# Attention query split cut into half-width pieces with earlier query loads, ScalarE loop reordered, and extra semaphore increments before output-projection DMAs

A Trainium2 kernel in raw Bass, reviewed for correctness before it was run.

## The reference

~~~python
import numpy as np
import jax
import jax.numpy as jnp
def _softmax(x, axis=-1):
    return jax.nn.softmax(x, axis=axis)
def _gelu(x):
    return jax.nn.gelu(x, approximate=True)
def _silu(x):
    return jax.nn.silu(x)
def _sigmoid(x):
    return jax.nn.sigmoid(x)
def _layernorm(x, axis=-1, eps=1e-05):
    m = jnp.mean(x, axis=axis, keepdims=True)
    v = jnp.var(x, axis=axis, keepdims=True)
    return (x - m) / jnp.sqrt(v + eps)
def _scatter_add(tgt, idx, src, axis=0):
    return tgt.at[idx].add(src)
def _segment_sum(src, seg, n):
    return jax.ops.segment_sum(src, seg, n)
kernel_name = 'mk_xattn_ffn_d1_seqx_r4_b41011'
def setup_inputs(seed: int=0):
    np.random.seed(seed)
    _w = jnp.asarray
    def _rec_inputs():
        import jax
        import jax.numpy as jnp
        _rk = jax.random.key(seed)
        x = -0.0005207 + 1.001 * jax.random.normal(jax.random.fold_in(_rk, 1), (16, 100, 1024), jnp.float32)
        _lenS = 100 - jax.random.randint(jax.random.fold_in(_rk, 7), (16,), 0, max(1, 100 // 4) + 1, jnp.int32)
        _lenS2 = 361 - jax.random.randint(jax.random.fold_in(_rk, 8), (16,), 0, max(1, 361 // 4) + 1, jnp.int32)
        _ctx_4096P = jax.random.normal(jax.random.fold_in(_rk, 11), (16, 16, 1024), jnp.float32)
        _ctx_4096c = jax.random.dirichlet(jax.random.fold_in(_rk, 511), 0.3 * jnp.ones((16,), jnp.float32), (16, 361))
        _ctx_4096t = jnp.einsum('bsk,bkd->bsd', _ctx_4096c, _ctx_4096P)
        _ctx_4096t = _ctx_4096t * jax.lax.rsqrt(jnp.mean(jnp.square(_ctx_4096t)) + 1e-12) * 0.953939
        ctx_4096 = -0.00010331 + 0.999899 * (_ctx_4096t + 0.3 * jax.random.normal(jax.random.fold_in(_rk, 611), (16, 361, 1024), jnp.float32))
        return (x, ctx_4096)
    x, ctx_4096 = _rec_inputs()
    def _L0_xattn_setup():
        import jax, jax.numpy as jnp
        import numpy as np
        import math
        HIDDEN = 1024
        N_HEADS = 32
        HEAD_DIM = 128
        N_KV_HEADS = 4
        N_GROUPS = N_HEADS // N_KV_HEADS
        key = jax.random.key(seed)
        ks = jax.random.split(key, 6)
        B, NL, S = (8, 64, 1024)
        latents = jax.random.normal(ks[0], (B, NL, HIDDEN), dtype=jnp.float32)
        context = jax.random.normal(ks[1], (B, S, HIDDEN), dtype=jnp.float32)
        scale = 1.0 / math.sqrt(HIDDEN)
        Wq = jax.random.normal(ks[2], (HIDDEN, N_HEADS * HEAD_DIM), dtype=jnp.float32) * scale
        Wk = jax.random.normal(ks[3], (HIDDEN, N_KV_HEADS * HEAD_DIM), dtype=jnp.float32) * scale
        Wv = jax.random.normal(ks[4], (HIDDEN, N_KV_HEADS * HEAD_DIM), dtype=jnp.float32) * scale
        Wo = jax.random.normal(ks[5], (N_HEADS * HEAD_DIM, HIDDEN), dtype=jnp.float32) * scale
        return {'latents': latents, 'context': context, 'Wq': Wq, 'Wk': Wk, 'Wv': Wv, 'Wo': Wo}
    _L0_xattn_all = _L0_xattn_setup()
    _L0_xattn_in = {k: v for k, v in _L0_xattn_all.items() if k in ('Wq', 'Wk', 'Wv', 'Wo')}
    del _L0_xattn_all
    def _L0_ffn_setup():
        import jax, jax.numpy as jnp
        import numpy as np
        DIM = 1024
        INTER = 3584
        SPARSITY = 64
        RANK = 16
        key = jax.random.key(seed)
        ks = jax.random.split(key, 5)
        B, T = (64, 1)
        x = jax.random.normal(ks[0], (B, T, DIM), dtype=jnp.float32)
        c1_w = jax.random.normal(ks[1], (RANK, DIM), dtype=jnp.float32) * (1.0 / np.sqrt(DIM))
        c2_w = jax.random.normal(ks[2], (INTER, RANK), dtype=jnp.float32) * (1.0 / np.sqrt(RANK))
        w1 = jax.random.normal(ks[3], (INTER, DIM), dtype=jnp.float32) * (1.0 / np.sqrt(DIM))
        w2t = jax.random.normal(ks[4], (INTER, DIM), dtype=jnp.float32) * (1.0 / np.sqrt(INTER))
        return {'x': x, 'c1_w': c1_w, 'c2_w': c2_w, 'w1': w1, 'w2t': w2t}
    _L0_ffn_all = _L0_ffn_setup()
    _L0_ffn_in = {k: v for k, v in _L0_ffn_all.items() if k in ('c1_w', 'c2_w', 'w1', 'w2t')}
    del _L0_ffn_all
    return {'x': x, 'ctx_4096': ctx_4096, 'L0_xattn_Wq': _L0_xattn_in['Wq'], 'L0_xattn_Wk': _L0_xattn_in['Wk'], 'L0_xattn_Wv': _L0_xattn_in['Wv'], 'L0_xattn_Wo': _L0_xattn_in['Wo'], 'L0_ffn_c1_w': _L0_ffn_in['c1_w'], 'L0_ffn_c2_w': _L0_ffn_in['c2_w'], 'L0_ffn_w1': _L0_ffn_in['w1'], 'L0_ffn_w2t': _L0_ffn_in['w2t']}
def reference(x, ctx_4096, L0_xattn_Wq, L0_xattn_Wk, L0_xattn_Wv, L0_xattn_Wo, L0_ffn_c1_w, L0_ffn_c2_w, L0_ffn_w1, L0_ffn_w2t):
    import jax
    import jax.numpy as jnp
    def _L0_xattn_ref(latents, context, Wq, Wk, Wv, Wo):
        import jax, jax.numpy as jnp
        import numpy as np
        import math
        HIDDEN = 1024
        N_HEADS = 32
        HEAD_DIM = 128
        N_KV_HEADS = 4
        N_GROUPS = N_HEADS // N_KV_HEADS
        b, q_len, _ = latents.shape
        kv_len = q_len + context.shape[1]
        hidden_states = jnp.concatenate([context, latents], axis=1)
        q = (latents @ Wq).reshape(b, q_len, N_KV_HEADS, N_GROUPS, HEAD_DIM)
        k = (hidden_states @ Wk).reshape(b, kv_len, N_KV_HEADS, HEAD_DIM)
        v = (hidden_states @ Wv).reshape(b, kv_len, N_KV_HEADS, HEAD_DIM)
        scale = 1.0 / math.sqrt(HEAD_DIM)
        scores = jnp.einsum('bqhgd,bkhd->bhgqk', q, k) * scale
        attn = jax.nn.softmax(scores.astype(jnp.float32), axis=-1).astype(q.dtype)
        out = jnp.einsum('bhgqk,bkhd->bqhgd', attn, v)
        out = out.reshape(b, q_len, N_HEADS * HEAD_DIM)
        return out @ Wo
    def _L0_ffn_ref(x, c1_w, c2_w, w1, w2t):
        import jax, jax.numpy as jnp
        import numpy as np
        DIM = 1024
        INTER = 3584
        SPARSITY = 64
        RANK = 16
        B, T, M = x.shape
        xf = x.reshape(B * T, M)
        inter = xf @ c1_w.T @ c2_w.T
        n_blocks = INTER // SPARSITY
        blk = inter.reshape(B * T, n_blocks, SPARSITY)
        idx = jnp.argmax(blk, axis=-1) + jnp.arange(0, INTER, SPARSITY)
        w1_g = w1[idx]
        w2_g = w2t[idx]
        h = jax.nn.relu(jnp.einsum('bkm,bm->bk', w1_g, xf))
        out = jnp.einsum('bk,bkm->bm', h, w2_g)
        return out.reshape(B, T, M)
    x = x + _L0_xattn_ref(_layernorm(x, axis=-1), ctx_4096, L0_xattn_Wq, L0_xattn_Wk, L0_xattn_Wv, L0_xattn_Wo)
    x = x + _L0_ffn_ref(_layernorm(x, axis=-1), L0_ffn_c1_w, L0_ffn_c2_w, L0_ffn_w1, L0_ffn_w2t)
    return x
_drawn_inputs = setup_inputs
def setup_inputs(seed=0):
    import zlib
    import numpy as np
    out = dict(_drawn_inputs(seed))
    spreads = {}
    factors = {}
    for name, (base, spread) in spreads.items():
        noise = np.random.default_rng([zlib.crc32(name.encode()), seed]).standard_normal(out[name].shape)
        drawn = base * np.exp(spread * noise) if base else spread * noise
        out[name] = jnp.asarray(drawn.astype(out[name].dtype))
    for name, factor in factors.items():
        out[name] = (out[name] * factor).astype(out[name].dtype)
    return out
~~~

## The kernel before

This version passed the check below.

Parts that the change does not touch are left out, as marked.

~~~python
from contextlib import ExitStack
import concourse.bass as bass
from concourse import mybir
ALU = mybir.AluOpType
ACT = mybir.ActivationFunctionType
AX = mybir.AxisListType
F32 = mybir.dt.float32
F32R = mybir.dt.float32r
BF16 = mybir.dt.bfloat16
P = 128
EPS = 1e-5
PAIRS = ((0, 0), (0, 1), (1, 0))
def product(pe, out, left, right, chunks):
    for c in range(chunks):
        for a, b in PAIRS:
            last = pe.matmul(out, left(a, c), right(b, c),
                             start=(c == 0 and (a, b) == PAIRS[0]),
                             stop=(c == chunks - 1 and (a, b) == PAIRS[-1]))
    return last
def make_identity(nc, ident, ident_bf, made):
    with nc.Block() as block:
        @block.gpsimd
# ... lines 23 to 29 left out
def split_kv_weights(nc, sem, sources, wkv):
# ... lines 31 to 33 left out
    with ExitStack() as mem:
        raw = mem.enter_context(nc.sbuf_tensor("kvw_raw", [P, 2, chunks, width], F32))
# ... lines 36 to 41 left out
        def _(act):
            for w in range(2):
                act.wait_ge(landed[w], 16)
                act.activation(wkv[:, w, 0], raw[:, w], ACT.Copy).then_inc(high, 1)
        @block.vector
        def _(dve):
            for w in range(2):
                dve.wait_ge(high, w + 1)
                dve.tensor_tensor(wkv[:, w, 1], raw[:, w], wkv[:, w, 0].bitcast(F32),
                                  ALU.subtract).then_inc(low, 1)
def normalise(nc, sem, name, source, xt, ident):
    batches, rows, hidden = source.shape
# ... lines 54 to 58 left out
    high, low = sem(name + "_high"), sem(name + "_low")
    waited = sem(name + "_waited")
    STEPS = 7
    with ExitStack() as mem:
        def sb(n, shape, dt=F32):
            return mem.enter_context(nc.sbuf_tensor(f"{name}_{n}", shape, dt))
# ... lines 65 to 69 left out
        turned_ps = [mem.enter_context(nc.psum_tensor(f"{name}_ps{i}", [P, chunks, P], F32)) for i in range(2)]
        block = mem.enter_context(nc.Block())
        @block.sync
        def _(sp):
            for b in range(2):
                sp.dma_start(raw[b][:rows, :], source[b]).then_inc(landed[b], 16)
            with sp.Fori(0, batches // 2 - 1) as i:
                for b in range(2):
                    sp.wait_ge(used, 2 * i + b + 1)
                    sp.dma_start(raw[b][:rows, :],
                                 source[bass.ds(2 * i + b + 2, 1)].rearrange("a r n -> (a r) n")).then_inc(landed[b], 16)
        @block.vector
        def _(dve):
            def norm(k, p):
# ... lines 84 to 89 left out
                dve.wait_ge(step, STEPS * b + 1)
                dve.sem_inc(waited, 1)
                dve.bn_aggr(m[:rows, :], s[:rows, :, :]).then_inc(step, 1)
                dve.wait_ge(step, STEPS * b + 2)
# ... lines 94 to 97 left out
                dve.scalar_tensor_tensor(out=v[:rows, 3:4], in0=v[:rows, 2:3], scalar=v[:rows, 2:3],
                                         in1=v[:rows, 0:1], op0=ALU.mult, op1=ALU.mult).then_inc(step, 1)
                dve.wait_ge(step, STEPS * b + 5)
                dve.tensor_scalar(v[:rows, 4:5], v[:rows, 3:4], -0.5, 1.5, ALU.mult, ALU.add).then_inc(step, 1)
                dve.wait_ge(step, STEPS * b + 6)
                dve.tensor_tensor(v[:rows, 5:6], v[:rows, 2:3], v[:rows, 4:5], ALU.mult).then_inc(step, 1)
                dve.wait_ge(step, STEPS * b + 7)
                dve.tensor_scalar(xn[p][:rows, :], raw[p][:rows, :], m[:rows, 0:1], v[:rows, 5:6],
                                  ALU.subtract, ALU.mult).then_inc(ready, 1)
            def low_part(b, p):
                dve.wait_ge(high, b + 1)
                at = slice(b * rows, b * rows + rows) if isinstance(b, int) else bass.ds(b * rows, rows)
                dve.tensor_tensor(xt[:, 1, :, at], turned_ps[p][:, :, :rows], xt[:, 0, :, at].bitcast(F32),
                                  ALU.subtract).then_inc(low, 1)
            norm(0, 0)
            with dve.Fori(0, batches // 2 - 1) as i:
# ... lines 114 to 126 left out
        def _(act):
# ... lines 128 to 130 left out
            def high_part(b, p):
                act.wait_ge(turned, b + 1)
                at = slice(b * rows, b * rows + rows) if isinstance(b, int) else bass.ds(b * rows, rows)
                act.activation(xt[:, 0, :, at], turned_ps[p][:, :, :rows], ACT.Copy).then_inc(high, 1)
            root(0, 0)
            with act.Fori(0, batches // 2 - 1) as i:
# ... lines 137 to 157 left out
def project_queries(nc, sem, wq, xt, q_dram, xt_dram, scale, batches, rows):
# ... lines 159 to 168 left out
    with ExitStack() as mem:
        def sb(n, shape, dt=F32):
            return mem.enter_context(nc.sbuf_tensor(n, shape, dt))
# ... lines 172 to 174 left out
        acc = mem.enter_context(nc.psum_tensor("q_acc", [P, 2, tiles, 512], F32))
# ... lines 176 to 179 left out
        def _(sp):
            def load(h, p):
                at = slice(h * P, (h + 1) * P) if isinstance(h, int) else bass.ds(h * P, P)
                sp.dma_start(raw[p][:, :, :], wq_v[:, :, at]).then_inc(landed[p], 16)
            def store(h, p):
                sp.wait_ge(out_act, 2 * h + 2 + 4)
# ... lines 186 to 190 left out
            for part in range(2):
                sp.dma_start(xt_dram[part], xt[:, part].bitcast(F32)).then_inc(saved, 16)
            with sp.Fori(0, heads // 2 - 1) as i:
                for p in range(2):
# ... lines 195 to 209 left out
        def _(act):
            def split(k, p):
                act.wait_ge(landed[p], 16 * (k + 1))
                act.activation(w[p][:, 0], raw[p][:, :, :], ACT.Copy).then_inc(high, 1)
            def evacuate(k, p):
                h = 2 * k + p
# ... lines 216 to 230 left out
        def _(dve):
            def split(k, p):
                dve.wait_ge(high, 2 * k + p + 1)
                dve.tensor_tensor(w[p][:, 1], raw[p][:, :, :], w[p][:, 0].bitcast(F32),
                                  ALU.subtract).then_inc(low, 1)
            def evacuate(k, p):
                h = 2 * k + p
                dve.wait_ge(stage_free[p], 16 * (k + 1))
                for t in (1, 3):
                    dve.wait_ge(summed, tiles * h + t + 1)
                    dve.tensor_scalar(stage[p][:, t * width:(t + 1) * width], acc[:, p, t, :width], scale, None,
                                      ALU.mult).then_inc(out_dve, 1)
            split(0, 0)
            split(0, 1)
# ... lines 245 to 251 left out
        def _(pe):
            with pe.Fori(0, heads // 2) as i:
                for p in range(2):
                    h = 2 * i + p
                    pe.wait_ge(low, h + 1)
                    for t in range(tiles):
                        pe.wait_ge(out_act if t % 2 == 0 else out_dve, 2 * h + t // 2 + 1)
                        product(pe, acc[:, p, t, :width], lambda a, c: w[p][:, a, c, :],
                                lambda a, c: xt[:, a, c, t * width:(t + 1) * width], chunks).then_inc(summed, 1)
def attend(nc, sem, ctx, xt_dram, q_dram, wkv, o_dram, ident):
# ... lines 262 to 270 left out
    NC = len(kv_chunks)
# ... lines 272 to 276 left out
    NT = len(tiles)
    N = groups * NT
    first_o = chunks + groups + NC
    U = first_o + 2 * groups
    SB, TB, JB, RB, LAG = 3, 2, 3, 4, 3
# ... lines 282 to 289 left out
    o_free = [sem(f"o_free{i}") for i in range(2)]
    cleared, waited = sem("attend_cleared"), sem("attend_waited")
    with ExitStack() as mem:
        def sb(n, shape, dt=F32):
            return mem.enter_context(nc.sbuf_tensor(n, shape, dt))
# ... lines 295 to 306 left out
        scores = mem.enter_context(nc.psum_tensor("scores", [P, SB, 512], F32))
        turned = mem.enter_context(nc.psum_tensor("turned", [P, TB, 512], F32))
        shared = mem.enter_context(nc.psum_tensor("shared", [P, JB, 512], F32))
        block = mem.enter_context(nc.Block())
        q_v = q_dram.rearrange("b d (g h) r -> g b d (h r)", g=groups)
        o_v = o_dram.rearrange("(g h) d (b r) -> g b d h r", g=groups, b=batches)
        def shared_bank(u):
            if u < chunks:
                return shared[:, u % JB, :keys_ctx]
            if u < chunks + groups:
                return shared[:, u % JB, :kvp]
            n = kv_chunks[u - chunks - groups][1]
            return shared[:n, u % JB, :]
        def shared_part(u, part, dt):
            if u < chunks:
                return hst[:, part, u, :keys_ctx].bitcast(dt)
            if u < chunks + groups:
                return kt[:, part, u - chunks, :].bitcast(dt)
            k = u - chunks - groups
            return v[:kv_chunks[k][1], part, k, :].bitcast(dt)
        def turned_tile(i, n):
            return turned[:, i % TB, :NC * tile].rearrange("p (k n) -> p k n", k=NC)[:, :, :n]
        @block.sync
        def _(sp):
            def load_ctx(b):
                rows_b = ctx[bass.ds(b, 1)].rearrange("a r n -> (a r) n")
                sp.dma_start(ctx_raw[:, :full, :],
                             rows_b[:full * P, :].rearrange("(c p) n -> p c n", p=P)).then_inc(ctx_landed, 16)
                sp.dma_start(ctx_raw[:keys_ctx - full * P, full, :], rows_b[full * P:, :]).then_inc(ctx_landed, 16)
            def load_q(b, g):
                sp.dma_start(q_raw[g % 2][:, :],
                             q_v[g, bass.ds(b, 1)].rearrange("a d n -> (a d) n")).then_inc(q_landed[g % 2], 16)
            def batch(b, last):
                sp.wait_ge(shared_free, U * b + JB)
                for part in range(2):
                    sp.dma_start(hst[:, part, :, keys_ctx:kv].bitcast(F32),
                                 xt_dram[part, :, :, bass.ds(b * rows, rows)]).then_inc(lat_landed, 16)
                load_q(b, 0)
                load_q(b, 1)
                if not last:
                    sp.wait_ge(shared_full, U * b + chunks)
                    load_ctx(b + 1)
                for g in range(groups):
                    sp.wait_ge(shared_free, U * b + first_o + 2 * g + 2 + JB)
                    sp.dma_start(o_v[g, bass.ds(b, 1)].rearrange("a d h r -> (a d) h r"),
                                 o[g % 2][:, :].rearrange("p (h r) -> p h r", h=per)).then_inc(o_free[g % 2], 16)
                    if g + 2 < groups:
                        sp.wait_ge(q_split, groups * b + g + 1)
                        load_q(b, g + 2)
            load_ctx(0)
            with sp.Fori(0, batches - 1) as b:
                batch(b, False)
            batch(batches - 1, True)
            for p in range(2):
                sp.wait_ge(o_free[p], 16 * (1 + groups // 2 * batches))
        @block.gpsimd
        def _(pool):
            pool.memset(hst[:, :, :, kv:].bitcast(F32), 0.0).then_inc(cleared, 1)
            pool.memset(probs[:, :, :], 0.0).then_inc(cleared, 1)
            pool.sem_inc(shared_free, JB)
            pool.sem_inc(o_free[0], 16)
            pool.sem_inc(o_free[1], 16)
            def split_q(b, g):
                pool.wait_ge(q_landed[g % 2], 16 * (groups // 2 * b + g // 2 + 1))
                if g >= 2:
                    pool.wait_ge(s_full, N * b + NT * (g - 1))
                pool.sem_inc(waited, 1)
                pool.tensor_copy(q[g % 2][:, 0, :], q_raw[g % 2][:, :]).then_inc(q_high, 1)
                pool.wait_ge(q_high, groups * b + g + 1)
                pool.tensor_tensor(q[g % 2][:, 1, :], q_raw[g % 2][:, :], q[g % 2][:, 0, :].bitcast(F32),
                                   ALU.subtract).then_inc(q_split, 1)
            with pool.Fori(0, batches) as b:
                split_q(b, 0)
                split_q(b, 1)
                for i in range(N):
                    g, t = divmod(i, NT)
                    n = tiles[t][1]
                    pool.wait_ge(inverted, N * b + i + 1)
                    pool.sem_inc(waited, 1)
                    pool.tensor_scalar(probs[:n, i % RB, :kv], probs[:n, i % RB, :kv], inverse[:n, i % RB:i % RB + 1],
                                       1.0, ALU.mult, ALU.mult).then_inc(scaled, 1)
                    if t == 2 and 1 <= g and g + 1 < groups:
                        split_q(b, g + 1)
        @block.tensor
        def _(pe):
            pe.wait_ge(cleared, 2)
            with pe.Fori(0, batches) as b:
                def take(u):
                    pe.wait_ge(shared_free, U * b + u + 1)
                    return shared[:, u % JB]
                pe.wait_ge(ctx_landed, 32 * (b + 1))
                for c in range(chunks):
                    bank = take(c)
                    for r, (a, n) in enumerate(row_chunks):
                        last = pe.transpose(bank[:, a:a + n], ctx_raw[:n, r, c * P:(c + 1) * P], ident[:n, :n])
                    last.then_inc(shared_full, 1)
                pe.wait_ge(lat_landed, 32 * (b + 1))
                pe.wait_ge(shared_free, U * b + chunks + JB)
                for g in range(groups):
                    bank = take(chunks + g)
                    product(pe, bank[:, :kvp], lambda a, c: wkv[:, 0, a, c, g * P:(g + 1) * P],
                            lambda a, c: hst[:, a, c, :], chunks).then_inc(shared_full, 1)
                for k, (at, n) in enumerate(kv_chunks):
                    bank = take(chunks + groups + k)
                    product(pe, bank[:n, :], lambda a, c: hst[:, a, c, at:at + n],
                            lambda a, c: wkv[:, 1, a, c, :], chunks).then_inc(shared_full, 1)
                def score(i):
                    g, t = divmod(i, NT)
                    at, n = tiles[t]
                    if t == 0:
                        pe.wait_ge(q_split, groups * b + g + 1)
                    if i >= SB:
                        pe.wait_ge(exped, N * b + i - SB + 1)
                    product(pe, scores[:n, i % SB, :kvp], lambda a, c: q[g % 2][:, a, at:at + n],
                            lambda a, c: kt[:, a, g, :], 1).then_inc(s_full, 1)
                def turn(i):
                    t = i % NT
                    n = tiles[t][1]
                    pe.wait_ge(scaled, N * b + i + 1)
                    if i >= TB:
                        pe.wait_ge(pt_low, N * b + i - TB + 1)
                    for k in range(NC):
                        last = pe.transpose(turned[:, i % TB, k * tile:k * tile + n],
                                            probs[:n, i % RB, k * P:(k + 1) * P], ident[:n, :n])
                    last.then_inc(pt_full, 1)
                def weigh(g, h):
                    pe.wait_ge(pt_low, N * b + NT * g + half_at[h])
                    bank = take(first_o + 2 * g + h)
                    for k, (at, n) in enumerate(kv_chunks):
                        for a, c in PAIRS:
                            last = pe.matmul(bank[:, :half], v[:n, a, k, g * P:(g + 1) * P],
                                             pt[:n, c, k, h * half:(h + 1) * half],
                                             start=(k == 0 and (a, c) == PAIRS[0]),
                                             stop=(k == NC - 1 and (a, c) == PAIRS[-1]))
                    last.then_inc(shared_full, 1)
                pe.wait_ge(shared_free, U * b + first_o + JB)
                for i in range(N + LAG + 2):
                    if i < N:
                        score(i)
                    j = i - LAG
                    if 0 <= j < N:
                        turn(j)
                    for g in range(groups):
                        for h in range(2):
                            if j == NT * g + half_at[h] + 1:
                                weigh(g, h)
        @block.scalar
        def _(act):
            with act.Fori(0, batches) as b:
                for u in range(first_o):
                    act.wait_ge(shared_full, U * b + u + 1)
                    act.activation(shared_part(u, 0, F32R), shared_bank(u), ACT.Copy).then_inc(shared_high, 1)
                for i in range(N + LAG):
                    if i < N:
                        n = tiles[i % NT][1]
                        act.wait_ge(s_max, N * b + i + 1)
                        if i >= RB:
                            act.wait_ge(pt_full, N * b + i - RB + 1)
                        act.activation(probs[:n, i % RB, :kv], scores[:n, i % SB, :kv], ACT.Exp,
                                       bias=negmax[:n, i % RB:i % RB + 1],
                                       accum_out=total[:n, i % RB:i % RB + 1]).then_inc(exped, 1)
                    j = i - LAG
                    if j >= 0:
                        at, n = tiles[j % NT]
                        act.wait_ge(pt_full, N * b + j + 1)
                        act.activation(pt[:, 0, :, at:at + n], turned_tile(j, n), ACT.Copy).then_inc(pt_high, 1)
        @block.vector
        def _(dve):
            with dve.Fori(0, batches) as b:
                for u in range(first_o):
                    dve.wait_ge(shared_high, first_o * b + u + 1)
                    dve.tensor_tensor(shared_part(u, 1, F32R), shared_bank(u), shared_part(u, 0, F32),
                                      ALU.subtract).then_inc(shared_free, 1)
                for i in range(N + LAG + 4):
                    if i < N:
                        n = tiles[i % NT][1]
                        dve.wait_ge(s_full, N * b + i + 1)
                        if i >= RB:
                            dve.wait_ge(exped, N * b + i - RB + 1)
                        dve.tensor_reduce(negmax[:n, i % RB:i % RB + 1], scores[:n, i % SB, :kv], AX.X, ALU.max,
                                          negate=True).then_inc(s_max, 1)
                    if 1 <= i < N + 1:
                        j = i - 1
                        n = tiles[j % NT][1]
                        dve.wait_ge(exped, N * b + j + 1)
                        if j >= RB:
                            dve.wait_ge(scaled, N * b + j - RB + 1)
                        dve.reciprocal(inverse[:n, j % RB:j % RB + 1],
                                       total[:n, j % RB:j % RB + 1]).then_inc(inverted, 1)
                    j = i - LAG
                    if 0 <= j < N:
                        at, n = tiles[j % NT]
                        dve.wait_ge(pt_high, N * b + j + 1)
                        dve.tensor_tensor(pt[:, 1, :, at:at + n], turned_tile(j, n),
                                          pt[:, 0, :, at:at + n].bitcast(F32), ALU.subtract).then_inc(pt_low, 1)
                    for g in range(groups):
                        for h in range(2):
                            if j == NT * g + half_at[h] + 2:
                                dve.wait_ge(shared_full, U * b + first_o + 2 * g + h + 1)
                                dve.wait_ge(o_free[g % 2], 16 * (groups // 2 * b + g // 2 + 1))
                                dve.tensor_copy(o[g % 2][:, h * half:(h + 1) * half],
                                                shared[:, (first_o + 2 * g + h) % JB, :half]).then_inc(shared_free, 1)
def gate_weights(nc, sem, c1, c2, x1t, c1t, c2t, z, ident):
    rank, hidden = c1.shape
# ... lines 511 to 518 left out
    with ExitStack() as mem:
        c1_raw = mem.enter_context(nc.sbuf_tensor("c1_raw", [P, hidden], F32))
        c2_raw = mem.enter_context(nc.sbuf_tensor("c2_raw", [P, blocks, P], F32))
        banks = mem.enter_context(nc.psum_tensor("gate_banks", [P, 8, 512], F32))
# ... lines 523 to 552 left out
        def _(act):
            for h in range(2):
                act.wait_ge(full, h + 1)
                act.activation(c1t[:, 0, 4 * h:4 * h + 4, :], banks[:, h, :].rearrange("p (c n) -> p c n", c=4),
                               ACT.Copy).then_inc(high, 1)
        @block.vector
        def _(dve):
            for h in range(2):
                dve.wait_ge(high, h + 1)
                dve.tensor_tensor(c1t[:, 1, 4 * h:4 * h + 4, :], banks[:, h, :].rearrange("p (c n) -> p c n", c=4),
                                  c1t[:, 0, 4 * h:4 * h + 4, :].bitcast(F32), ALU.subtract).then_inc(done, 1)
            for r in range(rounds):
                dve.wait_ge(full, 3 + r)
# ... lines 566 to 570 left out
def hidden_layer(nc, sem, w1, x1t, c2t, z, h_dram, ident, ident_bf, sparsity):
# ... lines 572 to 585 left out
    stored = [sem(f"h_stored{i}") for i in range(2)]
    waited = sem("gate_waited")
    STEPS = 8
    with ExitStack() as mem:
        def sb(n, shape, dt=F32):
            return mem.enter_context(nc.sbuf_tensor("hid_" + n, shape, dt))
# ... lines 592 to 601 left out
        gate = mem.enter_context(nc.psum_tensor("gate", [P, 2, 512], F32))
        turn = mem.enter_context(nc.psum_tensor("turn", [P, 2, 512], F32))
        acc = mem.enter_context(nc.psum_tensor("hid_acc", [P, tiles, 512], F32))
# ... lines 605 to 643 left out
        def _(pe):
# ... lines 645 to 651 left out
            def gates(j, s):
                lo, n = parts[s]
                pe.sem_inc(waited, 1)
                for k in range(n):
                    last = pe.matmul(gate[:, k // 4, (k % 4) * P:(k % 4 + 1) * P],
# ... lines 657 to 700 left out
        def _(act):
            def high_part(j, p, s):
                act.wait_ge(turned, 2 * j + s + 1)
                act.activation(w[p][:, 0, 4 * s:4 * s + 4, :], turn[:, s, :].rearrange("q (c n) -> q c n", c=4),
                               ACT.Copy).then_inc(high, 1)
            def mask_part(j, s):
                lo, n = parts[s]
                a, e = lo * P, min((lo + n) * P, tokens)
                act.wait_ge(mask_turned, 2 * j + s + 1)
                act.wait_ge(h_out, tiles * (j + 1))
                act.activation(mask_t[:, a:e], turn[:, s, :].bitcast(BF16)[:, :e - a], ACT.Copy).then_inc(mask_out, 1)
            def body(i, p, more):
                j = 2 * i + p
# ... lines 714 to 723 left out
        def _(dve):
            def low_part(j, p, s):
                dve.wait_ge(high, 2 * j + s + 1)
                dve.tensor_tensor(w[p][:, 1, 4 * s:4 * s + 4, :], turn[:, s, :].rearrange("q (c n) -> q c n", c=4),
                                  w[p][:, 0, 4 * s:4 * s + 4, :].bitcast(F32), ALU.subtract).then_inc(low, 1)
            def pick(j, p, s):
                lo, n = parts[s]
# ... lines 731 to 734 left out
                dve.wait_ge(gated, 2 * j + s + 1)
                dve.tensor_reduce(top[:, at], values, AX.X, ALU.max).then_inc(step, 1)
                dve.wait_ge(step, k + 1)
                dve.tensor_tensor(equal[:, at, :], values, spread(top[:, at], g), ALU.is_equal).then_inc(compared, 1)
                dve.wait_ge(compared, 2 * j + s + 1)
                dve.tensor_tensor(equal[:, at, :], equal[:, at, :],
                                  key_bf[:, :].rearrange("q (a c) -> q a c", a=1).to_broadcast([P, g, sparsity]),
                                  ALU.mult).then_inc(step, 1)
                dve.wait_ge(step, k + 2)
                dve.tensor_reduce(lead[:, at], equal[:, at, :], AX.X, ALU.max).then_inc(step, 1)
                dve.wait_ge(step, k + 3)
                dve.tensor_tensor(mask[p][:, at, :], equal[:, at, :], spread(lead[:, at], g),
# ... lines 747 to 751 left out
            def evacuate(i, p, t):
                j = 2 * i + p
                dve.wait_ge(summed, tiles * (j + 1) + t + 1)
                if t == 0:
                    dve.wait_ge(mask_out, 2 * j + 4)
                    dve.wait_ge(stored[p], 16 * (i + 1))
                at = slice(t * width, (t + 1) * width)
                dve.scalar_tensor_tensor(out=h[p][:, at], in0=acc[:, t, :width], scalar=0.0, in1=mask_t[:, at],
                                         op0=ALU.max, op1=ALU.mult).then_inc(h_out, 1)
            def body(i, p, more):
                j = 2 * i + p
# ... lines 763 to 775 left out
            pick(0, 0, 0)
            pick(0, 0, 1)
            over_blocks(dve, body)
def project_out(nc, sem, name, left, weights, residual, out):
    chunks, _, tokens = left.shape
    cols = 512
    halves = weights.shape[1] // cols
    per = 4
    quads = chunks // per
    whole = tokens // P
    tail = tokens - whole * P
    tiles = whole + 1
    w_landed = [sem(f"{name}_w_landed{i}") for i in range(2)]
    l_landed = [sem(f"{name}_l_landed{i}") for i in range(2)]
    r_landed = [sem(f"{name}_r_landed{i}") for i in range(2)]
    stored = [sem(f"{name}_stored{i}") for i in range(2)]
    w_high, w_low = sem(name + "_w_high"), sem(name + "_w_low")
    l_high, l_low = sem(name + "_l_high"), sem(name + "_l_low")
    used, added = sem(name + "_used"), sem(name + "_added")
    assert whole % 2 == 0
    with ExitStack() as mem:
        def sb(n, shape, dt=F32):
            return mem.enter_context(nc.sbuf_tensor(f"{name}_{n}", shape, dt))
        w_raw = [sb(f"w_raw{i}", [P, per, cols]) for i in range(2)]
        w = sb("w", [P, 2, chunks, cols], F32R)
        l_raw = [sb(f"l_raw{i}", [P, per, P]) for i in range(2)]
        l = [sb(f"l{i}", [P, 2, per, P], F32R) for i in range(2)]
        res = [sb(f"res{i}", [P, cols]) for i in range(2)]
        y = [sb(f"y{i}", [P, cols]) for i in range(2)]
        acc = [mem.enter_context(nc.psum_tensor(f"{name}_acc{i}", [P, cols], F32)) for i in range(2)]
        block = mem.enter_context(nc.Block())
        left_v = left.rearrange("(q k) d t -> q d k t", k=per)
        w_v = weights.rearrange("(q k p) n -> q p k n", k=per, p=P)
        def over_tiles(eng, h, body):
            base = h * tiles
            body(0, base // 2, base % 2, P)
            with eng.Fori(0, (whole - 2) // 2) as i:
                for s in (1, 2):
                    body(2 * i + s, i + (base + s) // 2, (base + s) % 2, P)
            for last in (whole - 1, whole):
                body(last, (base + last) // 2, (base + last) % 2, P if last < whole else tail)
        @block.sync
        def _(sp):
            def rows_of(tt, h, rows):
                return bass.ds(tt * P, rows), slice(h * cols, (h + 1) * cols)
            def store(tt, h, i, p, rows):
                sp.wait_ge(added, 2 * i + p + 1 + 2)
                sp.dma_start(out[rows_of(tt, h, rows)], y[p][:rows, :]).then_inc(stored[p], 16)
            for h in range(halves):
                def tile_loads(tt, i, p, rows):
                    n = 2 * i + p
                    sp.dma_start(res[p][:rows, :], residual[rows_of(tt, h, rows)]).then_inc(r_landed[p], 16)
                    for m in range(quads):
                        if isinstance(tt, int) and tt == 0:
                            sp.wait_ge(w_low, h * quads + m + 1)
                            sp.dma_start(w_raw[(h * quads + m) % 2][:, :, :],
                                         w_v[m, :, :, h * cols:(h + 1) * cols]).then_inc(w_landed[(h * quads + m) % 2], 16)
                        sp.wait_ge(l_low, n * quads + m + 1)
                        sp.dma_start(l_raw[(p * quads + m) % 2][:, :, :rows],
                                     left_v[m][:, :, bass.ds(tt * P, rows)]).then_inc(l_landed[(p * quads + m) % 2], 16)
                        if m == 3 and not (isinstance(i, int) and n == 0):
                            if isinstance(tt, int) and tt == 0:
                                store(whole, h - 1, i + p - 1, 1 - p, tail)
                            else:
                                store(tt - 1, h, i + p - 1, 1 - p, P)
                over_tiles(sp, h, tile_loads)
            store(whole, halves - 1, (halves * tiles - 1) // 2, (halves * tiles - 1) % 2, tail)
            for p in range(2):
                sp.wait_ge(stored[p], 16 * (1 + halves * tiles // 2))
        @block.gpsimd
        def _(pool):
            pool.sem_inc(w_low, 2)
            pool.sem_inc(l_low, 2)
            pool.sem_inc(used, 2)
            pool.sem_inc(added, 2)
            pool.sem_inc(stored[0], 16)
            pool.sem_inc(stored[1], 16)
        @block.scalar
        def _(act):
            for h in range(halves):
                def high_parts(tt, i, p, rows):
                    n = 2 * i + p
                    for m in range(quads):
                        j = p * quads + m
                        if isinstance(tt, int) and tt == 0:
                            g = h * quads + m
                            act.wait_ge(w_landed[g % 2], 16 * (g // 2 + 1))
                            if h:
                                act.wait_ge(used, 2 + ((tiles - 1) * quads + m + 1) + (h - 1) * tiles * quads)
                            act.activation(w[:, 0, m * per:(m + 1) * per], w_raw[g % 2][:, :, :],
                                           ACT.Copy).then_inc(w_high, 1)
                        act.wait_ge(l_landed[j % 2], 16 * (i * quads + j // 2 + 1))
                        act.wait_ge(used, n * quads + m + 1)
                        act.activation(l[j % 2][:, 0, :, :rows], l_raw[j % 2][:, :, :rows],
                                       ACT.Copy).then_inc(l_high, 1)
                over_tiles(act, h, high_parts)
        @block.vector
        def _(dve):
            def add(i, p, rows):
                dve.wait_ge(used, 2 + quads * (2 * i + p + 1))
                dve.wait_ge(r_landed[p], 16 * (i + 1))
                dve.wait_ge(stored[p], 16 * (i + 1))
                dve.tensor_tensor(y[p][:rows, :], acc[p][:rows, :], res[p][:rows, :], ALU.add).then_inc(added, 1)
            for h in range(halves):
                def low_parts(tt, i, p, rows):
                    n = 2 * i + p
                    for m in range(quads):
                        j = p * quads + m
                        if isinstance(tt, int) and tt == 0:
                            g = h * quads + m
                            dve.wait_ge(w_high, g + 1)
                            dve.tensor_tensor(w[:, 1, m * per:(m + 1) * per], w_raw[g % 2][:, :, :],
                                              w[:, 0, m * per:(m + 1) * per].bitcast(F32),
                                              ALU.subtract).then_inc(w_low, 1)
                        dve.wait_ge(l_high, n * quads + m + 1)
                        dve.tensor_tensor(l[j % 2][:, 1, :, :rows], l_raw[j % 2][:, :, :rows],
                                          l[j % 2][:, 0, :, :rows].bitcast(F32), ALU.subtract).then_inc(l_low, 1)
                        if m == 1 and not (isinstance(n, int) and n == 0):
                            before = tail if isinstance(tt, int) and tt == 0 else P
# ... lines 895 to 898 left out
        def _(pe):
            for h in range(halves):
                def sums(tt, i, p, rows):
                    n = 2 * i + p
                    pe.wait_ge(added, n + 1)
                    for m in range(quads):
                        j = p * quads + m
# ... lines 906 to 908 left out
                        for k in range(per):
                            for a, c in PAIRS:
                                last = pe.matmul(acc[p][:rows, :], l[j % 2][:, a, k, :rows], w[:, c, m * per + k, :],
                                                 start=(m == 0 and k == 0 and (a, c) == PAIRS[0]),
                                                 stop=(m == quads - 1 and k == per - 1 and (a, c) == PAIRS[-1]))
                        last.then_inc(used, 1)
                over_tiles(pe, h, sums)
def cross_attention_and_sparse_ffn(nc, x, ctx, wq, wk, wv, wo, c1, c2, w1, w2t, out):
# ... lines 917 to 926 left out
    def scratch(name, shape, dt=F32):
        return nc.dram_tensor(name, shape, dt).ap()
    with ExitStack() as ctx_all:
        def sem(name):
            return ctx_all.enter_context(nc.semaphore(name))
        def sb(mem, name, shape, dt=F32):
            return mem.enter_context(nc.sbuf_tensor(name, shape, dt))
# ... lines 934 to 962 left out
_INS = ['x', 'ctx_4096', 'L0_xattn_Wq', 'L0_xattn_Wk', 'L0_xattn_Wv', 'L0_xattn_Wo',
        'L0_ffn_c1_w', 'L0_ffn_c2_w', 'L0_ffn_w1', 'L0_ffn_w2t']
def kernel(**inputs):
# ... lines 966 to 971 left out
    for name in _INS:
        a = _np.ascontiguousarray(inputs[name])
        arrays[f"in_{name}_dram"] = a
        args.append(nc.dram_tensor(f"in_{name}_dram", a.shape, _mybir.dt.from_np(a.dtype), kind="ExternalInput").ap())
    shape = inputs['x'].shape
    args.append(nc.dram_tensor("out_0_dram", shape, _mybir.dt.from_np(_np.dtype('float32')), kind="ExternalOutput").ap())
# ... lines 978 to 981 left out
~~~

## The change

The change spreads the GpSimd work of splitting a query group into high and low float32r parts over four score tiles, in half-width pieces, so that it no longer delays the probability scaling in one lump. Groups 2 and 3 of the queries are now loaded as soon as their raw buffers are free, ahead of the output stores. ScalarE evacuates the transposed probabilities before the next exponential, so VectorE and TensorE get them sooner. In the output projection the sync engine passes each of two waits in a separate `sem_inc(waited, 1)` before it issues the DMA.

~~~diff
--- before.py
+++ after.py
@@ -345,15 +345,15 @@
                 load_q(b, 1)
                 if not last:
                     sp.wait_ge(shared_full, U * b + chunks)
                     load_ctx(b + 1)
+                for g in range(2, groups):
+                    sp.wait_ge(q_split, 2 * (groups * b + g - 1))
+                    load_q(b, g)
                 for g in range(groups):
                     sp.wait_ge(shared_free, U * b + first_o + 2 * g + 2 + JB)
                     sp.dma_start(o_v[g, bass.ds(b, 1)].rearrange("a d h r -> (a d) h r"),
                                  o[g % 2][:, :].rearrange("p (h r) -> p h r", h=per)).then_inc(o_free[g % 2], 16)
-                    if g + 2 < groups:
-                        sp.wait_ge(q_split, groups * b + g + 1)
-                        load_q(b, g + 2)
             load_ctx(0)
             with sp.Fori(0, batches - 1) as b:
                 batch(b, False)
             batch(batches - 1, True)
@@ -365,29 +365,36 @@
             pool.memset(probs[:, :, :], 0.0).then_inc(cleared, 1)
             pool.sem_inc(shared_free, JB)
             pool.sem_inc(o_free[0], 16)
             pool.sem_inc(o_free[1], 16)
-            def split_q(b, g):
-                pool.wait_ge(q_landed[g % 2], 16 * (groups // 2 * b + g // 2 + 1))
-                if g >= 2:
-                    pool.wait_ge(s_full, N * b + NT * (g - 1))
-                pool.sem_inc(waited, 1)
-                pool.tensor_copy(q[g % 2][:, 0, :], q_raw[g % 2][:, :]).then_inc(q_high, 1)
-                pool.wait_ge(q_high, groups * b + g + 1)
-                pool.tensor_tensor(q[g % 2][:, 1, :], q_raw[g % 2][:, :], q[g % 2][:, 0, :].bitcast(F32),
-                                   ALU.subtract).then_inc(q_split, 1)
+            def split_q(b, g, part, h):
+                at = slice(h * half, (h + 1) * half)
+                if part == 0 and h == 0:
+                    pool.wait_ge(q_landed[g % 2], 16 * (groups // 2 * b + g // 2 + 1))
+                    if g >= 2:
+                        pool.wait_ge(s_full, N * b + NT * (g - 1))
+                    pool.sem_inc(waited, 1)
+                if part == 0:
+                    pool.tensor_scalar(q[g % 2][:, 0, at], q_raw[g % 2][:, at], 1.0, 1.0,
+                                       ALU.mult, ALU.mult).then_inc(q_high, 1)
+                else:
+                    pool.wait_ge(q_high, 2 * (groups * b + g) + h + 1)
+                    pool.tensor_tensor(q[g % 2][:, 1, at], q_raw[g % 2][:, at], q[g % 2][:, 0, at].bitcast(F32),
+                                       ALU.subtract).then_inc(q_split, 1)
             with pool.Fori(0, batches) as b:
-                split_q(b, 0)
-                split_q(b, 1)
+                for g in range(2):
+                    for h in range(2):
+                        for part in range(2):
+                            split_q(b, g, part, h)
                 for i in range(N):
                     g, t = divmod(i, NT)
                     n = tiles[t][1]
                     pool.wait_ge(inverted, N * b + i + 1)
                     pool.sem_inc(waited, 1)
                     pool.tensor_scalar(probs[:n, i % RB, :kv], probs[:n, i % RB, :kv], inverse[:n, i % RB:i % RB + 1],
                                        1.0, ALU.mult, ALU.mult).then_inc(scaled, 1)
-                    if t == 2 and 1 <= g and g + 1 < groups:
-                        split_q(b, g + 1)
+                    if 1 <= g and g + 1 < groups and 0 <= t - 1 < 4:
+                        split_q(b, g + 1, (t - 1) % 2, (t - 1) // 2)
         @block.tensor
         def _(pe):
             pe.wait_ge(cleared, 2)
             with pe.Fori(0, batches) as b:
@@ -413,9 +420,9 @@
                 def score(i):
                     g, t = divmod(i, NT)
                     at, n = tiles[t]
                     if t == 0:
-                        pe.wait_ge(q_split, groups * b + g + 1)
+                        pe.wait_ge(q_split, 2 * (groups * b + g + 1))
                     if i >= SB:
                         pe.wait_ge(exped, N * b + i - SB + 1)
                     product(pe, scores[:n, i % SB, :kvp], lambda a, c: q[g % 2][:, a, at:at + n],
                             lambda a, c: kt[:, a, g, :], 1).then_inc(s_full, 1)
@@ -456,21 +463,21 @@
                 for u in range(first_o):
                     act.wait_ge(shared_full, U * b + u + 1)
                     act.activation(shared_part(u, 0, F32R), shared_bank(u), ACT.Copy).then_inc(shared_high, 1)
                 for i in range(N + LAG):
+                    j = i - LAG
+                    if j >= 0:
+                        at, n = tiles[j % NT]
+                        act.wait_ge(pt_full, N * b + j + 1)
+                        act.activation(pt[:, 0, :, at:at + n], turned_tile(j, n), ACT.Copy).then_inc(pt_high, 1)
                     if i < N:
                         n = tiles[i % NT][1]
                         act.wait_ge(s_max, N * b + i + 1)
                         if i >= RB:
                             act.wait_ge(pt_full, N * b + i - RB + 1)
                         act.activation(probs[:n, i % RB, :kv], scores[:n, i % SB, :kv], ACT.Exp,
                                        bias=negmax[:n, i % RB:i % RB + 1],
                                        accum_out=total[:n, i % RB:i % RB + 1]).then_inc(exped, 1)
-                    j = i - LAG
-                    if j >= 0:
-                        at, n = tiles[j % NT]
-                        act.wait_ge(pt_full, N * b + j + 1)
-                        act.activation(pt[:, 0, :, at:at + n], turned_tile(j, n), ACT.Copy).then_inc(pt_high, 1)
         @block.vector
         def _(dve):
             with dve.Fori(0, batches) as b:
                 for u in range(first_o):
@@ -790,9 +797,9 @@
     r_landed = [sem(f"{name}_r_landed{i}") for i in range(2)]
     stored = [sem(f"{name}_stored{i}") for i in range(2)]
     w_high, w_low = sem(name + "_w_high"), sem(name + "_w_low")
     l_high, l_low = sem(name + "_l_high"), sem(name + "_l_low")
-    used, added = sem(name + "_used"), sem(name + "_added")
+    used, added, waited = sem(name + "_used"), sem(name + "_added"), sem(name + "_waited")
     assert whole % 2 == 0
     with ExitStack() as mem:
         def sb(n, shape, dt=F32):
             return mem.enter_context(nc.sbuf_tensor(f"{name}_{n}", shape, dt))
@@ -819,8 +826,9 @@
             def rows_of(tt, h, rows):
                 return bass.ds(tt * P, rows), slice(h * cols, (h + 1) * cols)
             def store(tt, h, i, p, rows):
                 sp.wait_ge(added, 2 * i + p + 1 + 2)
+                sp.sem_inc(waited, 1)
                 sp.dma_start(out[rows_of(tt, h, rows)], y[p][:rows, :]).then_inc(stored[p], 16)
             for h in range(halves):
                 def tile_loads(tt, i, p, rows):
                     n = 2 * i + p
@@ -830,8 +838,9 @@
                             sp.wait_ge(w_low, h * quads + m + 1)
                             sp.dma_start(w_raw[(h * quads + m) % 2][:, :, :],
                                          w_v[m, :, :, h * cols:(h + 1) * cols]).then_inc(w_landed[(h * quads + m) % 2], 16)
                         sp.wait_ge(l_low, n * quads + m + 1)
+                        sp.sem_inc(waited, 1)
                         sp.dma_start(l_raw[(p * quads + m) % 2][:, :, :rows],
                                      left_v[m][:, :, bass.ds(tt * P, rows)]).then_inc(l_landed[(p * quads + m) % 2], 16)
                         if m == 3 and not (isinstance(i, int) and n == 0):
                             if isinstance(tt, int) and tt == 0:
~~~

## The check

The check is the build for the chip, then a run in the instruction-level simulator with its race detector on. The run must end, and the outputs must be finite and agree with the reference within bounds. The ways it can end:

A. it passes
B. a data race: two accesses to the same memory (SBUF, PSUM or DRAM) that nothing orders, a PSUM bank conflict among them
C. a semaphore race: a wait that different increments can meet, or an increment or clear that is not ordered with a wait and can change what the wait sees
D. deadlock or hang: instructions wait on each other for ever, whether the build finds the cycle, the simulator stops, or the run times out
E. NaN or inf turns up in an output or on the way
F. wrong values: finite, but they differ from the reference by more than the check allows
G. a read of memory that was never written or still holds another tile's data, or an access out of bounds
H. the build refuses the kernel: no space, an operand or instruction that the hardware rules do not allow, or a check of the builder such as low-precision accumulation
I. the chip stops the program with an error

## The review, before the run

Sizes used: `groups`=4, `chunks`=8, `NC`=4, so `first_o`=16 and `U`=24. Each group has 8·100=800 query columns and `half`=400. Tiles of at most 128 columns give `NT`≥7; the tight case `NT`=7, `N`=28 is used below.

**q_split and q_high counts.** Each group now adds 2 to each semaphore, all from GpSimd.
- TensorE waits `2 * (groups * b + g + 1)`, which is both halves of group g.
- The low part waits `2 * (groups * b + g) + h + 1`. Pieces run h0-high, h0-low, h1-high, h1-low, both at batch start and at t=1..4, so the count names the right piece.
- Reaching `q_split` covers the high parts too, because each low part waited on its own `q_high`.

**q_raw reuse.** The load of group 2 waits for 2·(4b+1), and group 3 for 2·(4b+2). By then every read of that buffer by groups 0 and 1 is complete.
- GpSimd has already passed its previous `q_landed` wait, so no two loads fill the same count.
- The next batch's loads follow `shared_free` ≥ U·b+JB. That reaches back through the output matmuls and scores to the last split.

**q reuse.** The wait `s_full` ≥ N·b+NT·(g-1) stands only in the first piece. The other three pieces follow it on the same engine, so they are ordered after group g-2's scores. The half slices are disjoint and cover all 800 columns.

**ScalarE order, the place that deserves the least trust.** In iteration i the copy of tile i-3 now precedes the exponential of tile i.
- The copy needs `turn(i-3)`, which sits after `score(i)` on TensorE.
- `score(i)` needs exp(i-3). `turn(i-3)` needs scaled(i-3), from GpSimd behind the reciprocal of VectorE iteration i-2, and low(i-5), also from iteration i-2.
- exp(i) needs max(i), which needs only score(i) and earlier exponentials.
- VectorE's reciprocal(i-1) needs exp(i-1), from ScalarE's previous iteration. low(i-3) needs the copy of this iteration.
- Every edge goes to an earlier iteration or forward within this one, so no cycle forms.

**Late split.** With `NT`=7, group g's last piece runs after GpSimd's scale of tile 7g-3, while `score(7g)` waits for it. That scale needs reciprocal(7g-3) in VectorE iteration 7g-2, which needs nothing from `score(7g)`. The split formerly ran two tiles earlier, but the present place still has no cycle.

**SP order.** The two moved waits need only the splits at the start of GpSimd's batch, which depend on the first two loads. They cannot hold the stores that feed `o_free`.

**Buffers behind the ScalarE swap.**
- `probs[i % RB]` still waits for turn(i-4), now implied by the copy's stronger wait.
- `turned` is rewritten only after `pt_low`.
- `scores` is rewritten only after `exped`.
- A `pt` overwrite follows the `pt_full` of a turn issued after the matching `weigh`. For half 1, `weigh` comes after tile 7(g+1)+1, and the first overlapping copy is tile 7(g+1)+3.
- `n` and `at` are set again before each use.

**PSUM banks.** TensorE, ScalarE and VectorE are handed each bank by the same semaphores as before.

**tensor_scalar for tensor_copy.** x·1.0·1.0 is exact, and the output dtype is still float32r, so the split into high and low is unchanged. GpSimd already runs `tensor_scalar` on `probs` and writes float32r through `tensor_tensor`. A refusal of this combination is the main build risk.

**project_out.** `waited` is incremented by SP alone and never waited on. The wait still blocks the in-order sequencer ahead of the DMA. Counts stay in the low hundreds, and two more semaphores should fit. A name clash looks unlikely, since `normalise` and `project_out` already both appear to build their semaphore names from `name`.

Chances: A 89%, B 2%, C 2%, D 2%, E 0.5%, F 1%, G 0.5%, H 2.5%, I 0.5%.

Forecast: A

## The result

The version passed the check.

## An earlier try

An earlier version of this change deadlocked:

~~~text
DeadlockException: Deadlock detected!
simulate(): machine quiescent with 7 timeline(s) still parked — deadlock:
  core 0 I-1096: parked on SemWait { wait: SyncWait { sync_type: semaphore, id: 127, ant_name: Some("q_landed0"), wait_mode: sem_ge_reg, wait_value: None, wait_reg: Some("Pool_tmp_1092") }, receive_overhead_ns: 8 }
  core 0 I-1677: parked on SemWait { wait: SyncWait { sync_type: semaphore, id: 138, ant_name: Some("scaled"), wait_mode: sem_ge_reg, wait_value: None, wait_reg: Some("PE_tmp_1670") }, receive_overhead_ns: 12 }
  core 0 I-2142: parked on SemWait { wait: SyncWait { sync_type: semaphore, id: 139, ant_name: Some("pt_full"), wait_mode: sem_ge_reg, wait_value: None, wait_reg: Some("Activation_tmp_2122") }, receive_overhead_ns: 8 }
  core 0 I-2144: parked on DeviceAcquire { device: Engine { engine: Activation, component: WAIT_STAGE }, role: OTHER, parts: DeviceParts { mask: 65535, mode: 0 } }
  core 0 I-2461: parked on SemWait { wait: SyncWait { sync_type: semaphore, id: 140, ant_name: Some("pt_high"), wait_mode: sem_ge_reg, wait_value: None, wait_reg: Some("DVE_tmp_2409") }, receive_overhead_ns: 7 }
[cut]
~~~

From that version to this one:

~~~diff
--- before.py
+++ after.py
@@ -340,25 +340,25 @@
                 sp.wait_ge(shared_free, U * b + JB)
                 for part in range(2):
                     sp.dma_start(hst[:, part, :, keys_ctx:kv].bitcast(F32),
                                  xt_dram[part, :, :, bass.ds(b * rows, rows)]).then_inc(lat_landed, 16)
                 load_q(b, 0)
                 load_q(b, 1)
                 if not last:
                     sp.wait_ge(shared_full, U * b + chunks)
                     load_ctx(b + 1)
+                for g in range(2, groups):
+                    sp.wait_ge(q_split, 2 * (groups * b + g - 1))
+                    load_q(b, g)
                 for g in range(groups):
                     sp.wait_ge(shared_free, U * b + first_o + 2 * g + 2 + JB)
                     sp.dma_start(o_v[g, bass.ds(b, 1)].rearrange("a d h r -> (a d) h r"),
                                  o[g % 2][:, :].rearrange("p (h r) -> p h r", h=per)).then_inc(o_free[g % 2], 16)
-                    if g + 2 < groups:
-                        sp.wait_ge(q_split, 2 * (groups * b + g + 1))
-                        load_q(b, g + 2)
             load_ctx(0)
             with sp.Fori(0, batches - 1) as b:
                 batch(b, False)
             batch(batches - 1, True)
             for p in range(2):
                 sp.wait_ge(o_free[p], 16 * (1 + groups // 2 * batches))
         @block.gpsimd
         def _(pool):
             pool.memset(hst[:, :, :, kv:].bitcast(F32), 0.0).then_inc(cleared, 1)
@@ -833,18 +833,19 @@
                 def tile_loads(tt, i, p, rows):
                     n = 2 * i + p
                     sp.dma_start(res[p][:rows, :], residual[rows_of(tt, h, rows)]).then_inc(r_landed[p], 16)
                     for m in range(quads):
                         if isinstance(tt, int) and tt == 0:
                             sp.wait_ge(w_low, h * quads + m + 1)
                             sp.dma_start(w_raw[(h * quads + m) % 2][:, :, :],
                                          w_v[m, :, :, h * cols:(h + 1) * cols]).then_inc(w_landed[(h * quads + m) % 2], 16)
                         sp.wait_ge(l_low, n * quads + m + 1)
+                        sp.sem_inc(waited, 1)
                         sp.dma_start(l_raw[(p * quads + m) % 2][:, :, :rows],
                                      left_v[m][:, :, bass.ds(tt * P, rows)]).then_inc(l_landed[(p * quads + m) % 2], 16)
                         if m == 3 and not (isinstance(i, int) and n == 0):
                             if isinstance(tt, int) and tt == 0:
                                 store(whole, h - 1, i + p - 1, 1 - p, tail)
                             else:
                                 store(tt - 1, h, i + p - 1, 1 - p, P)
                 over_tiles(sp, h, tile_loads)
             store(whole, halves - 1, (halves * tiles - 1) // 2, (halves * tiles - 1) % 2, tail)
~~~

## Which parts matter

Each of these was run through the same check:

- the change without its part at lines 823 to 834 (from `sp.dma_start(out[rows_of(tt, h, rows)], y[p][:rows, :]).then_inc(store`) of the kernel before: passed the check

## Why

The earlier try and the run with a part left out show which part carries the result.

**The earlier deadlock.** The try already had the half-width pieces, but SP still issued `load_q(b, g + 2)` after the store of group g. `half_at` is left out above; it is taken here that half 1 of a group needs all `NT` tiles. Tiles are counted within one batch.

- GpSimd's code order is: scale of tile NT+1, then the first piece of group 2 (g=1, t=1), then scale of tile NT+2. That piece waits on `q_landed[g % 2]`, which is `q_landed0`.
- SP's order is: store of group 0, then the load of group 2. The store waits for both halves of group 0 in `shared_free`.
- VectorE copies out half 1 of group 0 when `j == NT * g + half_at[h] + 2`, so j=NT+2. In its loop this comes after the low part of tile NT+2, which waits on `pt_high`.
- ScalarE's copy of tile NT+2 waits on `pt_full`. TensorE's `turn(NT+2)` waits on `scaled`, and so on the scale of tile NT+2, which GpSimd holds behind the piece.

The cycle closes. The parked waits on `q_landed0`, `scaled`, `pt_full` and `pt_high` match it. The rest of the list is cut, so SP's own parked wait is not seen. The log does not name the trip.

In the kernel before, the split stood at `if t == 2`, behind the scale of tile NT+2. There the same store could proceed. Starting the pieces one tile earlier removed that margin.

**Why it holds now.** In each batch SP loads groups 2 and 3 before any of that batch's stores, after `sp.wait_ge(q_split, 2 * (groups * b + g - 1))`. That needs only the splits of groups 0 and 1, which GpSimd does at the head of the batch without an `s_full` wait. The chain from a piece of group 2 or 3 through an output store of the same batch is gone.

**The added `sem_inc` lines.** The try differs from this version also in one `sp.sem_inc(waited, 1)` in `project_out`. The run without the part at lines 823 to 834, which covers both such insertions, passed. So these lines neither cured the deadlock nor are needed for this check. What they are for is not settled.

**Counts.** Each group adds 2 to `q_high` and 2 to `q_split`. TensorE waits `2 * (groups * b + g + 1)`. Had it kept `groups * b + g + 1`, a score could have read a half of `q` not yet split (not run). SP's factor 2 keeps `q_raw` from being overwritten while the second half is still to be read; without it the load could come early (not run).

**Buffer `q`.** The wait `pool.wait_ge(s_full, N * b + NT * (g - 1))` stands only in the first piece. The other three follow on the same engine, so they inherit it.

**ScalarE order.** The copy of tile i-3 now precedes the exponential of tile i. It needs `turn(i-3)`, which stands after `score(i)` on TensorE and needs the scale of tile i-3 and the low part of tile i-5. None of these depends on the exponential of tile i. The old `pt_full` wait before the exponential asks for less than the copy's wait. The reorder was not run on its own.

Not settled: whether the half-width pieces or the ScalarE reorder gain time.

## On a chip

The pass does not show that the change is faster on a chip, nor that GpSimd's `tensor_scalar` rounds into the float32r high part there as it does in the simulator. Nothing shown settles either point.

## The review in hindsight

The forecast was right. The step that decided it is "The two moved waits need only the splits at the start of GpSimd's batch, which depend on the first two loads. They cannot hold the stores that feed `o_free`." That clears the new place of the loads.

One real gap: the review worked out only the last piece under "Late split" and wrote "The split formerly ran two tiles earlier". The first piece moved the other way, from t=2 to t=1. It never asked what that earlier wait on `q_landed` would meet, so it did not say that the early pieces depend on the loads standing ahead of the stores. Placing that piece between the scales of tiles NT+1 and NT+2, and VectorE's output copy behind the low part of tile NT+2, would have shown it by reading.

The review named a refused `tensor_scalar` as the main build risk; the build took it. It rightly judged the `waited` increments harmless: the check passed with them and without them.

## What to carry to other kernels

When a wait is moved earlier on one engine, follow what feeds it through every engine's code order, including DMAs queued behind unrelated stores: one tile of margin can be all that kept the loop from closing. Issue a load as soon as its buffer is free, rather than behind a store whose data depends on the consumer's later work. When one step is cut into pieces, check the first piece and the last, and recount every wait on its counter.
